# A change to a kernel

A Trainium2 kernel in Tile for eight cores. Each change is traced through the code before it is run; then its result is given, and at the end why.

## The inputs

From the reference program:

~~~python
kernel_name = 'mk_seq_preln_d1_jaxref_r8_93ebb0'
_drawn_inputs = setup_float32
def setup_float32(seed: int=0):
    np.random.seed(seed)
    _w = jnp.asarray
    def _L0_attn_setup():
        import jax, jax.numpy as jnp
        import numpy as np
        from jax import lax
        N_EMBD = 128
        N_HEAD = 16
        HEAD_DIM = N_EMBD // N_HEAD
        EPS = 1e-06
        B, T = (4, 256)
        def _feature_map(x):
            return jax.nn.elu(x) + 1.0
        key = jax.random.key(0)
        ks = jax.random.split(key, 5)
        scale = 1.0 / np.sqrt(N_EMBD)
        return {'x': jax.random.normal(ks[0], (B, T, N_EMBD), jnp.float32), 'W_attn': jax.random.normal(ks[1], (N_EMBD, 3 * N_EMBD), jnp.float32) * scale, 'b_attn': jax.random.normal(ks[2], (3 * N_EMBD,), jnp.float32) * 0.01, 'W_proj': jax.random.normal(ks[3], (N_EMBD, N_EMBD), jnp.float32) * scale, 'b_proj': jax.random.normal(ks[4], (N_EMBD,), jnp.float32) * 0.01}
    _L0_attn_in = _L0_attn_setup()
    def _L0_ffn_setup():
        import jax, jax.numpy as jnp
        import numpy as np
        B, S, D = (4, 256, 128)
        EXP = 4
        H = EXP * D
        E = 8
        TOP_K = 2
        key = jax.random.key(0)
        ks = jax.random.split(key, 8)
        scale1 = 1.0 / np.sqrt(D)
        scale2 = 1.0 / np.sqrt(H)
        x = jax.random.normal(ks[0], (B, S, D), dtype=jnp.float32)
        W1 = jax.random.uniform(ks[1], (E, D, H), jnp.float32, -scale1, scale1)
        b1 = jax.random.uniform(ks[2], (E, H), jnp.float32, -scale1, scale1)
        W2 = jax.random.uniform(ks[3], (E, H, D), jnp.float32, -scale2, scale2)
        b2 = jax.random.uniform(ks[4], (E, D), jnp.float32, -scale2, scale2)
        Wr = jax.random.uniform(ks[5], (D, E), jnp.float32, -scale1, scale1)
        br = jax.random.uniform(ks[6], (E,), jnp.float32, -scale1, scale1)
        return {'input_emb': x, 'W1': W1, 'b1': b1, 'W2': W2, 'b2': b2, 'Wr': Wr, 'br': br}
    _L0_ffn_in = _L0_ffn_setup()
    _d = {'L0_attn_x': _L0_attn_in['x'], 'L0_attn_W_attn': _L0_attn_in['W_attn'], 'L0_attn_b_attn': _L0_attn_in['b_attn'], 'L0_attn_W_proj': _L0_attn_in['W_proj'], 'L0_attn_b_proj': _L0_attn_in['b_proj'], 'L0_ffn_W1': _L0_ffn_in['W1'], 'L0_ffn_b1': _L0_ffn_in['b1'], 'L0_ffn_W2': _L0_ffn_in['W2'], 'L0_ffn_b2': _L0_ffn_in['b2'], 'L0_ffn_Wr': _L0_ffn_in['Wr'], 'L0_ffn_br': _L0_ffn_in['br']}
    _x0 = _d['L0_attn_x']
    _d['L0_attn_x'] = jax.random.normal(jax.random.fold_in(jax.random.key(0), 1), (16, 256, 128), dtype=_x0.dtype)
    del _x0
    return _d
def setup_float32(seed=0):
    import zlib
    import numpy as np
    out = dict(_drawn_inputs(seed))
    spreads = {}
    factors = {'L0_attn_b_attn': 3.594, 'L0_attn_b_proj': 3.761, 'L0_ffn_b1': 3.826, 'L0_ffn_b2': 3.225}
    for name, (base, spread) in spreads.items():
        noise = np.random.default_rng([zlib.crc32(name.encode()), seed]).standard_normal(out[name].shape)
        drawn = base * np.exp(spread * noise) if base else spread * noise
        out[name] = jnp.asarray(drawn.astype(out[name].dtype))
    for name, factor in factors.items():
        out[name] = (out[name] * factor).astype(out[name].dtype)
    return out
def setup_inputs():
    return {k: jnp.asarray(v).astype(jnp.bfloat16) for k, v in setup_float32(0).items()}
~~~

## The kernel

This version passes the check below.

~~~python
import ml_dtypes
import numpy as np
from concourse import bass, mybir
from concourse.libnrt import (
    CoreAddress,
    get_dma_mask_from_physical,
    logical_to_physical_core_id,
)
BF = mybir.dt.bfloat16
F32 = mybir.dt.float32
ACT = mybir.ActivationFunctionType
ALU = mybir.AluOpType
AX = mybir.AxisListType
RANKS = ("core_a", "core_b", "hbm")
C_ID, C_TRI, C_BLK, C_ONE, C_M64, C_RM = 0, 128, 256, 384, 512, 576
C_END = 580
def input_shard_spec():
    return {"L0_attn_x": (RANKS, None, None)}
def _consts():
    c = np.zeros((128, C_END), np.float32)
    p = np.arange(128)
    c[:, C_ID:C_ID + 128] = np.eye(128)
    c[:, C_TRI:C_TRI + 128] = p[:, None] <= p[None, :]
    c[:, C_BLK:C_BLK + 128] = (p[:, None] // 8) == (p[None, :] // 8)
    c[:, C_ONE:C_ONE + 128] = 1.0
    c[:, C_M64:C_M64 + 64] = (p[:, None] % 64) <= np.arange(64)[None, :]
    c[:, C_RM:C_RM + 4] = ((p[:, None] % 32) // 8) == np.arange(4)[None, :]
    return c.astype(ml_dtypes.bfloat16)
def kernel(tc, ins, outs):
    nc = tc.nc
    out = outs[0]
    x = ins["L0_attn_x"]
    PE, V, S, G = nc.tensor, nc.vector, nc.scalar, nc.gpsimd
    with (
        tc.tile_pool(name="w", bufs=1) as wp,
        tc.tile_pool(name="act", bufs=2) as ap,
        tc.tile_pool(name="hp", bufs=4) as hp,
        tc.tile_pool(name="psg", bufs=3, space=bass.MemoryType.PSUM) as psg,
        tc.tile_pool(name="pss", bufs=2, space=bass.MemoryType.PSUM) as pss,
        tc.tile_pool(name="psy", bufs=3, space=bass.MemoryType.PSUM) as psy,
    ):
        xs = [wp.tile([128, 2, 128], BF, name=f"xs{b}") for b in range(2)]
        cst = wp.tile([128, C_END], BF, name="cst")
        wat = wp.tile([128, 384], BF, name="wat")
        wpr = wp.tile([128, 128], BF, name="wpr")
        wr = wp.tile([128, 8], BF, name="wr")
        w1 = [wp.tile([128, 512], BF, name=f"w1_{e}") for e in range(8)]
        w2 = [wp.tile([128, 4, 128], BF, name=f"w2_{e}") for e in range(8)]
        brow = wp.tile([2, 384], BF, name="brow")
        bprow = wp.tile([1, 128], BF, name="bprow")
        brr = wp.tile([1, 8], BF, name="brr")
        b1r = wp.tile([32, 128], BF, name="b1r")
        b2r = wp.tile([8, 128], BF, name="b2r")
        b1t = wp.tile([128, 32], F32, name="b1t")
        eps5 = wp.tile([128, 1], F32, name="eps5")
        eps6 = wp.tile([128, 1], F32, name="eps6")
        neg1 = wp.tile([128, 1], F32, name="neg1")
        one2 = wp.tile([2, 256], BF, name="one2")
        every = wp.tile([128, 8, 4, 128], BF, name="every")
        res = [wp.tile([128, 2, 128], BF, name=f"res{b}") for b in range(2)]
        table = nc.inline_tensor(_consts(), name="own_consts")
        V.memset(eps5[:], 1e-5)
        V.memset(eps6[:], 1e-6)
        V.memset(neg1[:], -1.0)
        V.memset(one2[:], 1.0)
        V.memset(brow[:], 1.0)
        warm = ap.tile([128, 1], F32, name="warm")
        S.activation(warm[:], eps5[:], ACT.Ln, bias=eps5[:])
        for b in range(2):
            nc.sync.dma_start(out=xs[b][:], in_=x[b].rearrange("(n p) d -> p n d", p=128))
        nc.scalar.dma_start(out=cst[:], in_=table[:])
        nc.scalar.dma_start(out=wat[:], in_=ins["L0_attn_W_attn"][:, :])
        nc.gpsimd.dma_start(out=brow[0:1, :], in_=ins["L0_attn_b_attn"].rearrange("(o n) -> o n", o=1))
        nc.gpsimd.dma_start(out=bprow[:], in_=ins["L0_attn_b_proj"].rearrange("(o n) -> o n", o=1))
        nc.sync.dma_start(out=wpr[:], in_=ins["L0_attn_W_proj"][:, :])
        nc.gpsimd.dma_start(out=wr[:], in_=ins["L0_ffn_Wr"][:, :])
        nc.gpsimd.dma_start(out=brr[:], in_=ins["L0_ffn_br"].rearrange("(o n) -> o n", o=1))
        nc.gpsimd.dma_start(out=b1r[:], in_=ins["L0_ffn_b1"].rearrange("e (c p) -> (e c) p", p=128))
        nc.gpsimd.dma_start(out=b2r[:], in_=ins["L0_ffn_b2"][:, :])
        for e in range(8):
            nc.sync.dma_start(out=w1[e][:], in_=ins["L0_ffn_W1"][e])
            nc.sync.dma_start(out=w2[e][:], in_=ins["L0_ffn_W2"][e].rearrange("(c p) d -> p c d", p=128))
        G.memset(every[:], 0.0)
        ident = cst[:, C_ID:C_ID + 128]
        tri = cst[:, C_TRI:C_TRI + 128]
        blk = cst[:, C_BLK:C_BLK + 128]
        ones = cst[:, C_ONE:C_ONE + 128]
        m64 = cst[:, C_M64:C_M64 + 64]
        def layernorm(src, dst, b, tag):
            st = ap.tile([128, 2, 6], F32, name=f"st{tag}")
            mv = ap.tile([128, 2, 2], F32, name=f"mv{tag}")
            ln = ap.tile([128, 2], F32, name=f"ln{tag}")
            rs = ap.tile([128, 2], F32, name=f"rs{tag}")
            for n in range(2):
                V.bn_stats(out=st[:, n, :], in_=src[:, n, :])
                V.bn_aggr(out=mv[:, n, :], in_=st[:, n, :])
            S.activation(ln[:], mv[:, :, 1], ACT.Ln, bias=eps5[:])
            S.activation(rs[:], ln[:], ACT.Exp, scale=-0.5)
            for n in range(2):
                V.tensor_scalar(dst[:, n, :], src[:, n, :], mv[:, n, 0:1], rs[:, n:n + 1], ALU.subtract, ALU.mult)
        def transpose2(src, dst):
            tp = psg.tile([128, 256], BF, name="tp", tag="g")
            for n in range(2):
                PE.transpose(tp[:, n * 128:(n + 1) * 128], src[:, n, :], ident)
            S.activation(dst[:], tp[:], ACT.Copy)
        b1p = psg.tile([128, 32], BF, name="b1p", tag="g")
        PE.transpose(b1p[:], b1r[:], cst[0:32, C_ID:C_ID + 32])
        V.tensor_copy(b1t[:], b1p[:])
        state = {}
        def attention(b):
            xn = ap.tile([128, 2, 128], BF, name="xn")
            layernorm(xs[b], xn, b, "a")
            xt = ap.tile([128, 256], BF, name="xt")
            transpose2(xn, xt)
            def feature(ps, dst, shape, name):
                ex = ap.tile(shape, F32, name=name)
                S.activation(ex[:], ps, ACT.Exp, bias=neg1[:])
                V.scalar_tensor_tensor(dst, ex[:], 1.0, ps, ALU.min, ALU.max)
            qk = psg.tile([128, 512], F32, name="qk", tag="g")
            for j in range(2):
                o = qk[:, j * 256:(j + 1) * 256]
                PE.matmul(o, brow[:, j * 128:(j + 1) * 128], one2[:], start=True, stop=False)
                PE.matmul(o, wat[:, j * 128:(j + 1) * 128], xt[:], start=False, stop=True)
            qkf = ap.tile([128, 512], BF, name="qkf")
            feature(qk[:], qkf[:], [128, 512], "qke")
            qf, kf = qkf[:, 0:256], qkf[:, 256:512]
            kv = psg.tile([128, 2, 256], F32, name="kv", tag="g")
            for n in range(2):
                PE.matmul(kv[:, n, :], one2[:, 0:128], brow[:, 128:384], start=True, stop=False)
                PE.matmul(kv[:, n, :], xt[:, n * 128:(n + 1) * 128], wat[:, 128:384], start=False, stop=True)
            kt = ap.tile([128, 2, 128], BF, name="kt")
            feature(kv[:, :, 0:128], kt[:], [128, 2, 128], "kte")
            vt = ap.tile([128, 2, 128], BF, name="vt")
            vm = ap.tile([128, 2, 4, 128], BF, name="vm")
            G.memset(vm[:], 0.0)
            V.tensor_scalar(vt[:], kv[:, :, 128:256], 1.0, None, ALU.subtract)
            for n in range(2):
                src = kv[:, n, 128:256].rearrange("p (g r j) -> p r g j", g=4, r=4)
                for r in range(4):
                    dst = vm[:, n, r, :].rearrange("p (g r j) -> p r g j", g=4, r=4)
                    G.tensor_copy(dst[:, r], vt[:, n, :].rearrange("p (g r j) -> p r g j", g=4, r=4)[:, r])
            qm = ap.tile([128, 4, 256], BF, name="qm")
            for r in range(4):
                V.tensor_scalar(qm[:, r, :], qf, cst[:, C_RM + r:C_RM + r + 1], None, ALU.mult)
            sc = ap.tile([128, 4, 2, 4, 64], BF, name="sc")
            for g in range(4):
                ps = pss.tile([128, 512], F32, name="ps", tag="s")
                for n in range(2):
                    for c in range(2):
                        t0 = n * 128 + c * 64
                        PE.matmul(
                            ps[64 * c:64 * c + 64, n * 256:(n + 1) * 256],
                            kf[32 * g:32 * g + 32, t0:t0 + 64],
                            qm[32 * g:32 * g + 32, :, t0:t0 + 64],
                            start=True, stop=True, skip_group_check=True,
                            tile_position=(32 * g, 64 * c),
                        )
                V.tensor_tensor(
                    sc[:, g].rearrange("p n r t -> p (n r) t"),
                    ps[:].rearrange("p (a t) -> p a t", t=64),
                    m64.unsqueeze(1).broadcast_to([128, 8, 64]),
                    ALU.mult,
                )
            cd = psg.tile([128, 512], F32, name="cd", tag="g")
            cum, den = cd[:, 0:256], cd[:, 256:512]
            PE.matmul(cum[:, 0:128], kt[:, 0, :], tri, start=True, stop=True)
            PE.matmul(cum[:, 128:256], kt[:, 0, :], ones, start=True, stop=False)
            PE.matmul(cum[:, 128:256], kt[:, 1, :], tri, start=False, stop=True)
            qc = ap.tile([128, 256], BF, name="qc")
            V.tensor_tensor(qc[:], cum, qf, ALU.mult)
            PE.matmul(den, blk, qc[:], start=True, stop=True)
            dl = ap.tile([128, 256], F32, name="dl")
            rd = ap.tile([128, 256], F32, name="rd")
            S.activation(dl[:], den, ACT.Ln, bias=eps6[:])
            S.activation(rd[:], dl[:], ACT.Exp, scale=-1.0)
            sp = psg.tile([128, 3, 128], F32, name="sp", tag="g")
            PE.matmul(sp[:, 0, :], kt[0:64, 0, :], vt[0:64, 0, :], start=True, stop=True)
            PE.matmul(sp[:, 1, :], kt[:, 0, :], vt[:, 0, :], start=True, stop=True)
            PE.matmul(sp[:, 2, :], kt[:, 0, :], vt[:, 0, :], start=True, stop=False)
            PE.matmul(sp[:, 2, :], kt[0:64, 1, :], vt[0:64, 1, :], start=False, stop=True)
            stt = ap.tile([128, 3, 128], BF, name="stt")
            V.tensor_tensor(stt[:], sp[:], blk.unsqueeze(1).broadcast_to([128, 3, 128]), ALU.mult)
            yn = ap.tile([128, 256], BF, name="yn")
            ynv = yn[:].rearrange("p (n c t) -> p c n t", n=2, c=2)
            rdv = rd[:].rearrange("p (n c t) -> p c n t", n=2, c=2)
            for c in range(2):
                yp = psy.tile([128, 2, 64], F32, name="yp", tag="y")
                for n in range(2):
                    ch = 2 * n + c
                    if ch:
                        PE.matmul(yp[:, n, :], stt[:, ch - 1, :], qf[:, ch * 64:ch * 64 + 64],
                                  start=(n == (0 if c else 1)), stop=False, skip_group_check=True)
                for n in range(2):
                    ch = 2 * n + c
                    for g in range(4):
                        for r in range(4):
                            PE.matmul(
                                yp[32 * g:32 * g + 32, n, :],
                                vm[64 * c:64 * c + 64, n, r, 32 * g:32 * g + 32],
                                sc[64 * c:64 * c + 64, g, n, r, :],
                                start=False, stop=(r == 3), skip_group_check=True,
                                tile_position=(64 * c, 32 * g),
                            )
                V.tensor_tensor(ynv[:, c], yp[:], rdv[:, c], ALU.mult)
            xp = psg.tile([128, 2, 128], F32, name="xp", tag="g")
            for n in range(2):
                PE.matmul(xp[:, n, :], one2[0:1, 0:128], bprow[:], start=True, stop=False)
                PE.matmul(xp[:, n, :], ident, xs[b][:, n, :], start=False, stop=False)
                PE.matmul(xp[:, n, :], yn[:, n * 128:(n + 1) * 128], wpr[:], start=False, stop=True)
            x1 = ap.tile([128, 2, 128], F32, name="x1")
            V.tensor_copy(x1[:], xp[:])
            xn2 = ap.tile([128, 2, 128], BF, name="xn2")
            layernorm(x1, xn2, b, "b")
            xt2 = ap.tile([128, 256], BF, name="xt2")
            transpose2(xn2, xt2)
            lg = psg.tile([128, 2, 8], F32, name="lg", tag="g")
            for n in range(2):
                PE.matmul(lg[:, n, :], one2[0:1, 0:128], brr[:], start=True, stop=False)
                PE.matmul(lg[:, n, :], xt2[:, n * 128:(n + 1) * 128], wr[:], start=False, stop=True)
            m8 = ap.tile([128, 2, 8], F32, name="m8")
            df = ap.tile([128, 2, 8], F32, name="df")
            mk = ap.tile([128, 2, 8], F32, name="mk")
            r8 = ap.tile([128, 2, 8], F32, name="r8")
            rb = ap.tile([128, 2, 8], BF, name="rb")
            sm = ap.tile([128, 2], F32, name="sm")
            for n in range(2):
                V.max(m8[:, n, :], lg[:, n, :])
            V.tensor_tensor(df[:], lg[:], m8[:, :, 0:1].broadcast_to([128, 2, 8]), ALU.subtract)
            V.tensor_tensor(mk[:], lg[:], m8[:, :, 1:2].broadcast_to([128, 2, 8]), ALU.is_ge)
            S.activation(df[:], df[:], ACT.Exp)
            V.tensor_tensor(mk[:], mk[:], df[:], ALU.mult)
            V.tensor_reduce(sm[:], mk[:], AX.X, ALU.add)
            V.reciprocal(sm[:], sm[:])
            V.tensor_tensor(r8[:], mk[:], sm[:].unsqueeze(2).broadcast_to([128, 2, 8]), ALU.mult)
            V.tensor_copy(rb[:], r8[:])
            rtp = psg.tile([8, 256], BF, name="rtp", tag="g")
            for n in range(2):
                PE.transpose(rtp[:, n * 128:(n + 1) * 128], rb[:, n, :], ident)
            rt = ap.tile([8, 256], BF, name="rt")
            V.tensor_copy(rt[:], rtp[:])
            bp = psg.tile([128, 2, 128], F32, name="bp", tag="g")
            for n in range(2):
                PE.matmul(bp[:, n, :], rt[:, n * 128:(n + 1) * 128], b2r[:], start=True, stop=True)
            acc = ap.tile([128, 2, 128], F32, name="acc")
            V.tensor_tensor(acc[:], bp[:], x1[:], ALU.add)
            state[b] = (xt2, r8, acc)
        def moe(b):
            xt2, r8, acc = state[b]
            for e in range(8):
                ht = hp.tile([128, 4, 256], BF, name="ht")
                for c2 in range(2):
                    hps = psg.tile([128, 2, 256], F32, name="hps", tag="g")
                    for k in range(2):
                        c = 2 * c2 + k
                        PE.matmul(hps[:, k, :], w1[e][:, c * 128:(c + 1) * 128], xt2[:], start=True, stop=True)
                        bias = b1t[:, e * 4 + c:e * 4 + c + 1]
                        if c == 3:
                            V.tensor_scalar(ht[:, c, :], hps[:, k, :], bias, 0.0, ALU.add, ALU.max)
                        else:
                            S.activation(ht[:, c, :], hps[:, k, :], ACT.Relu, bias=bias)
                yo = psy.tile([128, 2, 128], F32, name="yo", tag="y")
                for n in range(2):
                    for c in range(4):
                        PE.matmul(yo[:, n, :], ht[:, c, n * 128:(n + 1) * 128], w2[e][:, c, :],
                                  start=(c == 0), stop=(c == 3))
                    dst = res[b] if e == 7 else acc
                    V.scalar_tensor_tensor(dst[:, n, :], yo[:, n, :], r8[:, n, e:e + 1], acc[:, n, :],
                                           ALU.mult, ALU.add)
        def send(b, cc, recv):
            for arm in tc.SwitchCoreId([mybir.EngineType.Pool], n=128):
                r = arm.logical % 8
                if r == 0:
                    cc.wait_entry_barrier(synchronizes=[])
                    cc.wait_inc(recv, 4 * 8 + 3 * 16, acquire=[every[:, :, 2 * b:2 * b + 2, :]])
                else:
                    dst = logical_to_physical_core_id(arm.logical - r, arm.node_id_4)
                    to = CoreAddress.from_physical(dst)
                    cc.remote_dma(
                        every[:, r, 2 * b:2 * b + 2, :], res[b][:], remote_sem=recv,
                        pid=to.pnc, routing_id=to.rid,
                        dma_engine_mask=get_dma_mask_from_physical(arm.pa.phys, dst),
                    )
        outv = out.rearrange("(r b) (n p) d -> b p r n d", r=8, p=128)
        attention(0)
        attention(1)
        with tc.collective(replica_groups=[list(range(8))], shared_outs=[every[:]], sems=2) as cc:
            for b in range(2):
                moe(b)
                send(b, cc, cc.sems[b])
                nc.sync.dma_start(out=outv[b, :, 0], in_=res[b][:])
                for r in range(1, 8):
                    eng = nc.sync if r % 2 else nc.scalar
                    eng.dma_start(out=outv[b, :, r], in_=every[:, r, 2 * b:2 * b + 2, :])
~~~

## The check

Each version is built for the chip and then run in the instruction-level simulator with its race detector on. The run must end, and the outputs must be finite and agree with the reference within bounds. A version can fail by a data race, a semaphore race, a deadlock, NaN or inf, wrong values, a read of memory that it has not written, or a refusal by the build. The simulator fills memory that was never written with NaN and refuses most reads of bytes that still belong to an earlier tile. Tile gives a tile its slot at its first write; tiles of one tag take their slots in the order in which the code first writes them, while other ready work may be reordered; a deadlock over slots is found when the kernel is built.

## Change 1, to the kernel above

~~~diff
--- before.py
+++ after.py
@@ -12,18 +12,20 @@
 ALU = mybir.AluOpType
 AX = mybir.AxisListType
 RANKS = ("core_a", "core_b", "hbm")
-C_ID, C_TRI, C_BLK, C_ONE, C_M64, C_RM = 0, 128, 256, 384, 512, 576
-C_END = 580
+C_ID, C_TRI, C_BLK, C_ONE, C_M64, C_NEG, C_RM = 0, 128, 256, 384, 512, 576, 640
+C_END = 644
 def input_shard_spec():
     return {"L0_attn_x": (RANKS, None, None)}
 def _consts():
     c = np.zeros((128, C_END), np.float32)
     p = np.arange(128)
+    t64 = np.arange(64)
     c[:, C_ID:C_ID + 128] = np.eye(128)
     c[:, C_TRI:C_TRI + 128] = p[:, None] <= p[None, :]
     c[:, C_BLK:C_BLK + 128] = (p[:, None] // 8) == (p[None, :] // 8)
     c[:, C_ONE:C_ONE + 128] = 1.0
-    c[:, C_M64:C_M64 + 64] = (p[:, None] % 64) <= np.arange(64)[None, :]
+    c[:, C_M64:C_M64 + 64] = (p[:, None] % 64) <= t64[None, :]
+    c[:, C_NEG:C_NEG + 64] = np.where((p[:, None] % 64) <= t64[None, :], 0.0, -1e38)
     c[:, C_RM:C_RM + 4] = ((p[:, None] % 32) // 8) == np.arange(4)[None, :]
     return c.astype(ml_dtypes.bfloat16)
 def kernel(tc, ins, outs):
@@ -36,57 +38,80 @@
         tc.tile_pool(name="act", bufs=2) as ap,
         tc.tile_pool(name="hp", bufs=4) as hp,
         tc.tile_pool(name="psg", bufs=3, space=bass.MemoryType.PSUM) as psg,
-        tc.tile_pool(name="pss", bufs=2, space=bass.MemoryType.PSUM) as pss,
-        tc.tile_pool(name="psy", bufs=3, space=bass.MemoryType.PSUM) as psy,
+        tc.tile_pool(name="psh", bufs=3, space=bass.MemoryType.PSUM) as psh,
+        tc.tile_pool(name="psy", bufs=2, space=bass.MemoryType.PSUM) as psy,
     ):
+        S.preload_act_table_set("natural_log_exp_and_others")
         xs = [wp.tile([128, 2, 128], BF, name=f"xs{b}") for b in range(2)]
         cst = wp.tile([128, C_END], BF, name="cst")
         wat = wp.tile([128, 384], BF, name="wat")
         wpr = wp.tile([128, 128], BF, name="wpr")
+        wr0 = wp.tile([128, 8], BF, name="wr0")
+        wrb = wp.tile([128, 8], BF, name="wrb")
         wr = wp.tile([128, 8], BF, name="wr")
-        w1 = [wp.tile([128, 512], BF, name=f"w1_{e}") for e in range(8)]
-        w2 = [wp.tile([128, 4, 128], BF, name=f"w2_{e}") for e in range(8)]
+        w1r = [wp.tile([128, 4, 512], BF, name=f"w1r{h}") for h in range(2)]
+        w1b = [wp.tile([128, 4, 512], BF, name=f"w1b{h}") for h in range(2)]
+        w1 = [wp.tile([128, 4, 128], BF, name=f"w1_{e}") for e in range(8)]
+        w2 = [wp.tile([128, 4, 4, 128], BF, name=f"w2_{h}") for h in range(2)]
         brow = wp.tile([2, 384], BF, name="brow")
         bprow = wp.tile([1, 128], BF, name="bprow")
-        brr = wp.tile([1, 8], BF, name="brr")
-        b1r = wp.tile([32, 128], BF, name="b1r")
         b2r = wp.tile([8, 128], BF, name="b2r")
-        b1t = wp.tile([128, 32], F32, name="b1t")
         eps5 = wp.tile([128, 1], F32, name="eps5")
         eps6 = wp.tile([128, 1], F32, name="eps6")
         neg1 = wp.tile([128, 1], F32, name="neg1")
         one2 = wp.tile([2, 256], BF, name="one2")
+        xn2s = [wp.tile([128, 2, 128], BF, name=f"xn2_{b}") for b in range(2)]
+        vms = [wp.tile([128, 2, 4, 128], BF, name=f"vm{b}") for b in range(2)]
         every = wp.tile([128, 8, 4, 128], BF, name="every")
         res = [wp.tile([128, 2, 128], BF, name=f"res{b}") for b in range(2)]
         table = nc.inline_tensor(_consts(), name="own_consts")
+        W1, W2 = ins["L0_ffn_W1"], ins["L0_ffn_W2"]
+        V.memset(brow[:], 1.0)
         V.memset(eps5[:], 1e-5)
         V.memset(eps6[:], 1e-6)
         V.memset(neg1[:], -1.0)
         V.memset(one2[:], 1.0)
-        V.memset(brow[:], 1.0)
-        warm = ap.tile([128, 1], F32, name="warm")
-        S.activation(warm[:], eps5[:], ACT.Ln, bias=eps5[:])
+        for h in range(2):
+            V.memset(w1b[h][96:128], 0.0)
+        V.memset(wrb[:], 0.0)
+        def row(ap1, n):
+            return ap1.rearrange("(o n) -> o n", o=1)
         for b in range(2):
-            nc.sync.dma_start(out=xs[b][:], in_=x[b].rearrange("(n p) d -> p n d", p=128))
+            nc.sync.dma_start(out=xs[b][:], in_=x[b].rearrange("(p n) d -> p n d", n=2))
         nc.scalar.dma_start(out=cst[:], in_=table[:])
         nc.scalar.dma_start(out=wat[:], in_=ins["L0_attn_W_attn"][:, :])
-        nc.gpsimd.dma_start(out=brow[0:1, :], in_=ins["L0_attn_b_attn"].rearrange("(o n) -> o n", o=1))
-        nc.gpsimd.dma_start(out=bprow[:], in_=ins["L0_attn_b_proj"].rearrange("(o n) -> o n", o=1))
+        nc.scalar.dma_start(out=brow[0:1, :], in_=row(ins["L0_attn_b_attn"], 384))
+        nc.scalar.dma_start(out=bprow[:], in_=row(ins["L0_attn_b_proj"], 128))
         nc.sync.dma_start(out=wpr[:], in_=ins["L0_attn_W_proj"][:, :])
-        nc.gpsimd.dma_start(out=wr[:], in_=ins["L0_ffn_Wr"][:, :])
-        nc.gpsimd.dma_start(out=brr[:], in_=ins["L0_ffn_br"].rearrange("(o n) -> o n", o=1))
-        nc.gpsimd.dma_start(out=b1r[:], in_=ins["L0_ffn_b1"].rearrange("e (c p) -> (e c) p", p=128))
+        for h in range(2):
+            es = slice(4 * h, 4 * h + 4)
+            nc.sync.dma_start(out=w1r[h][0:127], in_=W1[es, 0:127].rearrange("e p f -> p e f"))
+            nc.sync.dma_start(out=w1b[h][0:127], in_=W1[es, 127:128].rearrange("e p f -> p e f").broadcast_to([127, 4, 512]))
+            if h == 0:
+                nc.sync.dma_start(out=w1r[0][127:128], in_=ins["L0_ffn_b1"][0:4].rearrange("(o e) f -> o e f", o=1))
+                nc.sync.dma_start(out=w1r[1][127:128], in_=ins["L0_ffn_b1"][4:8].rearrange("(o e) f -> o e f", o=1))
+            nc.sync.dma_start(out=w2[h][:].rearrange("p e c d -> p e (c d)"),
+                              in_=W2[es].rearrange("e (p c) d -> p e (c d)", c=4))
+        nc.gpsimd.dma_start(out=wr0[0:127], in_=ins["L0_ffn_Wr"][0:127, :])
+        nc.gpsimd.dma_start(out=wr0[127:128], in_=row(ins["L0_ffn_br"], 8))
+        nc.gpsimd.dma_start(out=wrb[0:127], in_=ins["L0_ffn_Wr"][127:128, :].broadcast_to([127, 8]))
         nc.gpsimd.dma_start(out=b2r[:], in_=ins["L0_ffn_b2"][:, :])
-        for e in range(8):
-            nc.sync.dma_start(out=w1[e][:], in_=ins["L0_ffn_W1"][e])
-            nc.sync.dma_start(out=w2[e][:], in_=ins["L0_ffn_W2"][e].rearrange("(c p) d -> p c d", p=128))
-        G.memset(every[:], 0.0)
+        for b in range(2):
+            G.memset(vms[b][:], 0.0)
+            G.memset(xn2s[b][:, :, 127:128], 1.0)
+        G.tensor_tensor(wr[:], wr0[:], wrb[:], ALU.subtract)
+        V.memset(every[:], 0.0)
+        def fix_w1(e):
+            h, k = divmod(e, 4)
+            v = "p (q c) -> p c q"
+            G.tensor_tensor(w1[e][:], w1r[h][:, k].rearrange(v, c=4), w1b[h][:, k].rearrange(v, c=4), ALU.subtract)
         ident = cst[:, C_ID:C_ID + 128]
         tri = cst[:, C_TRI:C_TRI + 128]
         blk = cst[:, C_BLK:C_BLK + 128]
         ones = cst[:, C_ONE:C_ONE + 128]
         m64 = cst[:, C_M64:C_M64 + 64]
-        def layernorm(src, dst, b, tag):
+        neg = cst[:, C_NEG:C_NEG + 64]
+        def layernorm(src, dst, tag, w):
             st = ap.tile([128, 2, 6], F32, name=f"st{tag}")
             mv = ap.tile([128, 2, 2], F32, name=f"mv{tag}")
             ln = ap.tile([128, 2], F32, name=f"ln{tag}")
@@ -94,57 +119,63 @@
             for n in range(2):
                 V.bn_stats(out=st[:, n, :], in_=src[:, n, :])
                 V.bn_aggr(out=mv[:, n, :], in_=st[:, n, :])
+            yield
             S.activation(ln[:], mv[:, :, 1], ACT.Ln, bias=eps5[:])
             S.activation(rs[:], ln[:], ACT.Exp, scale=-0.5)
-            for n in range(2):
-                V.tensor_scalar(dst[:, n, :], src[:, n, :], mv[:, n, 0:1], rs[:, n:n + 1], ALU.subtract, ALU.mult)
-        def transpose2(src, dst):
-            tp = psg.tile([128, 256], BF, name="tp", tag="g")
-            for n in range(2):
-                PE.transpose(tp[:, n * 128:(n + 1) * 128], src[:, n, :], ident)
-            S.activation(dst[:], tp[:], ACT.Copy)
-        b1p = psg.tile([128, 32], BF, name="b1p", tag="g")
-        PE.transpose(b1p[:], b1r[:], cst[0:32, C_ID:C_ID + 32])
-        V.tensor_copy(b1t[:], b1p[:])
+            yield
+            for n in range(2):
+                V.tensor_scalar(dst[:, n, 0:w], src[:, n, 0:w], mv[:, n, 0:1], rs[:, n:n + 1], ALU.subtract, ALU.mult)
+            yield
         state = {}
         def attention(b):
             xn = ap.tile([128, 2, 128], BF, name="xn")
-            layernorm(xs[b], xn, b, "a")
+            yield from layernorm(xs[b], xn, "a", 128)
             xt = ap.tile([128, 256], BF, name="xt")
-            transpose2(xn, xt)
-            def feature(ps, dst, shape, name):
-                ex = ap.tile(shape, F32, name=name)
-                S.activation(ex[:], ps, ACT.Exp, bias=neg1[:])
-                V.scalar_tensor_tensor(dst, ex[:], 1.0, ps, ALU.min, ALU.max)
+            tp = psg.tile([128, 256], BF, name="tp", tag="g")
+            for n in range(2):
+                PE.transpose(tp[:, n * 128:(n + 1) * 128], xn[:, n, :], ident)
+            S.activation(xt[:].rearrange("d (p n) -> d n p", n=2), tp[:].rearrange("d (n p) -> d n p", n=2), ACT.Copy)
+            yield
             qk = psg.tile([128, 512], F32, name="qk", tag="g")
             for j in range(2):
                 o = qk[:, j * 256:(j + 1) * 256]
                 PE.matmul(o, brow[:, j * 128:(j + 1) * 128], one2[:], start=True, stop=False)
                 PE.matmul(o, wat[:, j * 128:(j + 1) * 128], xt[:], start=False, stop=True)
+            qke = ap.tile([128, 512], F32, name="qke")
+            S.activation(qke[:], qk[:], ACT.Exp, bias=neg1[:])
+            yield
+            vp = psg.tile([128, 2, 128], F32, name="vp", tag="g")
+            for n in range(2):
+                PE.matmul(vp[:, n, :], one2[0:1, 0:128], brow[0:1, 256:384], start=True, stop=False)
+                PE.matmul(vp[:, n, :], xt[:, n * 128:(n + 1) * 128], wat[:, 256:384], start=False, stop=True)
+            vt = ap.tile([128, 2, 128], BF, name="vt")
+            vm = vms[b]
+            S.activation(vt[:], vp[:], ACT.Copy)
+            for r in range(4):
+                v = "p n (g r j) -> p r n g j"
+                vs = vt[:].rearrange(v, g=4, r=4)[:, r]
+                vd = vm[:, :, r, :].rearrange(v, g=4, r=4)[:, r]
+                G.tensor_copy(vd, vs)
             qkf = ap.tile([128, 512], BF, name="qkf")
-            feature(qk[:], qkf[:], [128, 512], "qke")
             qf, kf = qkf[:, 0:256], qkf[:, 256:512]
-            kv = psg.tile([128, 2, 256], F32, name="kv", tag="g")
-            for n in range(2):
-                PE.matmul(kv[:, n, :], one2[:, 0:128], brow[:, 128:384], start=True, stop=False)
-                PE.matmul(kv[:, n, :], xt[:, n * 128:(n + 1) * 128], wat[:, 128:384], start=False, stop=True)
+            V.scalar_tensor_tensor(qkf[:], qke[:], 1.0, qk[:], ALU.min, ALU.max)
+            yield
+            ktp = psg.tile([128, 2, 128], BF, name="ktp", tag="g")
+            for n in range(2):
+                PE.transpose(ktp[:, n, :], kf[:, n * 128:(n + 1) * 128], ident)
             kt = ap.tile([128, 2, 128], BF, name="kt")
-            feature(kv[:, :, 0:128], kt[:], [128, 2, 128], "kte")
-            vt = ap.tile([128, 2, 128], BF, name="vt")
-            vm = ap.tile([128, 2, 4, 128], BF, name="vm")
-            G.memset(vm[:], 0.0)
-            V.tensor_scalar(vt[:], kv[:, :, 128:256], 1.0, None, ALU.subtract)
-            for n in range(2):
-                src = kv[:, n, 128:256].rearrange("p (g r j) -> p r g j", g=4, r=4)
-                for r in range(4):
-                    dst = vm[:, n, r, :].rearrange("p (g r j) -> p r g j", g=4, r=4)
-                    G.tensor_copy(dst[:, r], vt[:, n, :].rearrange("p (g r j) -> p r g j", g=4, r=4)[:, r])
+            S.activation(kt[:], ktp[:], ACT.Copy)
             qm = ap.tile([128, 4, 256], BF, name="qm")
             for r in range(4):
                 V.tensor_scalar(qm[:, r, :], qf, cst[:, C_RM + r:C_RM + r + 1], None, ALU.mult)
+            yield
             sc = ap.tile([128, 4, 2, 4, 64], BF, name="sc")
-            for g in range(4):
-                ps = pss.tile([128, 512], F32, name="ps", tag="s")
+            def scores(g):
+                ps = psh.tile([128, 512], F32, name="ps", tag="h")
+                on_act = g % 2 == 0
+                if on_act:
+                    PE.matmul(ps[:], ident, neg.unsqueeze(1).broadcast_to([128, 8, 64]),
+                              start=True, stop=False, skip_group_check=True)
                 for n in range(2):
                     for c in range(2):
                         t0 = n * 128 + c * 64
@@ -152,15 +183,21 @@
                             ps[64 * c:64 * c + 64, n * 256:(n + 1) * 256],
                             kf[32 * g:32 * g + 32, t0:t0 + 64],
                             qm[32 * g:32 * g + 32, :, t0:t0 + 64],
-                            start=True, stop=True, skip_group_check=True,
+                            start=not on_act, stop=True, skip_group_check=True,
                             tile_position=(32 * g, 64 * c),
                         )
-                V.tensor_tensor(
-                    sc[:, g].rearrange("p n r t -> p (n r) t"),
-                    ps[:].rearrange("p (a t) -> p a t", t=64),
-                    m64.unsqueeze(1).broadcast_to([128, 8, 64]),
-                    ALU.mult,
-                )
+                if on_act:
+                    S.activation(sc[:, g].rearrange("p n r t -> p (n r t)"), ps[:], ACT.Relu)
+                else:
+                    V.tensor_tensor(
+                        sc[:, g].rearrange("p n r t -> p (n r) t"),
+                        ps[:].rearrange("p (a t) -> p a t", t=64),
+                        m64.unsqueeze(1).broadcast_to([128, 8, 64]),
+                        ALU.mult,
+                    )
+            scores(0)
+            scores(1)
+            yield
             cd = psg.tile([128, 512], F32, name="cd", tag="g")
             cum, den = cd[:, 0:256], cd[:, 256:512]
             PE.matmul(cum[:, 0:128], kt[:, 0, :], tri, start=True, stop=True)
@@ -168,11 +205,17 @@
             PE.matmul(cum[:, 128:256], kt[:, 1, :], tri, start=False, stop=True)
             qc = ap.tile([128, 256], BF, name="qc")
             V.tensor_tensor(qc[:], cum, qf, ALU.mult)
+            yield
+            scores(2)
+            yield
+            scores(3)
+            yield
             PE.matmul(den, blk, qc[:], start=True, stop=True)
             dl = ap.tile([128, 256], F32, name="dl")
             rd = ap.tile([128, 256], F32, name="rd")
             S.activation(dl[:], den, ACT.Ln, bias=eps6[:])
             S.activation(rd[:], dl[:], ACT.Exp, scale=-1.0)
+            yield
             sp = psg.tile([128, 3, 128], F32, name="sp", tag="g")
             PE.matmul(sp[:, 0, :], kt[0:64, 0, :], vt[0:64, 0, :], start=True, stop=True)
             PE.matmul(sp[:, 1, :], kt[:, 0, :], vt[:, 0, :], start=True, stop=True)
@@ -180,47 +223,57 @@
             PE.matmul(sp[:, 2, :], kt[0:64, 1, :], vt[0:64, 1, :], start=False, stop=True)
             stt = ap.tile([128, 3, 128], BF, name="stt")
             V.tensor_tensor(stt[:], sp[:], blk.unsqueeze(1).broadcast_to([128, 3, 128]), ALU.mult)
+            yield
             yn = ap.tile([128, 256], BF, name="yn")
             ynv = yn[:].rearrange("p (n c t) -> p c n t", n=2, c=2)
             rdv = rd[:].rearrange("p (n c t) -> p c n t", n=2, c=2)
+            yps = [psy.tile([128, 2, 64], F32, name="yp", tag="y") for c in range(2)]
             for c in range(2):
-                yp = psy.tile([128, 2, 64], F32, name="yp", tag="y")
                 for n in range(2):
                     ch = 2 * n + c
                     if ch:
-                        PE.matmul(yp[:, n, :], stt[:, ch - 1, :], qf[:, ch * 64:ch * 64 + 64],
+                        PE.matmul(yps[c][:, n, :], stt[:, ch - 1, :], qf[:, ch * 64:ch * 64 + 64],
                                   start=(n == (0 if c else 1)), stop=False, skip_group_check=True)
-                for n in range(2):
-                    ch = 2 * n + c
+            for n in range(2):
+                for r in range(4):
                     for g in range(4):
-                        for r in range(4):
+                        for c in range(2):
                             PE.matmul(
-                                yp[32 * g:32 * g + 32, n, :],
+                                yps[c][32 * g:32 * g + 32, n, :],
                                 vm[64 * c:64 * c + 64, n, r, 32 * g:32 * g + 32],
                                 sc[64 * c:64 * c + 64, g, n, r, :],
                                 start=False, stop=(r == 3), skip_group_check=True,
                                 tile_position=(64 * c, 32 * g),
                             )
-                V.tensor_tensor(ynv[:, c], yp[:], rdv[:, c], ALU.mult)
+            for c in range(2):
+                V.tensor_tensor(ynv[:, c], yps[c][:], rdv[:, c], ALU.mult)
+            yield
             xp = psg.tile([128, 2, 128], F32, name="xp", tag="g")
-            for n in range(2):
-                PE.matmul(xp[:, n, :], one2[0:1, 0:128], bprow[:], start=True, stop=False)
-                PE.matmul(xp[:, n, :], ident, xs[b][:, n, :], start=False, stop=False)
-                PE.matmul(xp[:, n, :], yn[:, n * 128:(n + 1) * 128], wpr[:], start=False, stop=True)
-            x1 = ap.tile([128, 2, 128], F32, name="x1")
-            V.tensor_copy(x1[:], xp[:])
-            xn2 = ap.tile([128, 2, 128], BF, name="xn2")
-            layernorm(x1, xn2, b, "b")
+            ynn = yn[:].rearrange("k (p n) -> k n p", n=2)
+            for n in range(2):
+                PE.matmul(xp[:, n, :], one2[0:1, 0:128], bprow[:], start=(n == 0), stop=False, skip_group_check=True)
+                PE.matmul(xp[:, n, :], ident, xs[b][:, n, :], start=False, stop=False, skip_group_check=True)
+                PE.matmul(xp[:, n, :], ynn[:, n, :], wpr[:], start=False, stop=True, skip_group_check=True)
+            yield
+            xn2 = xn2s[b]
+            yield from layernorm(xp, xn2, "b", 127)
             xt2 = ap.tile([128, 256], BF, name="xt2")
-            transpose2(xn2, xt2)
+            tp = psg.tile([128, 256], BF, name="tp", tag="g")
+            for n in range(2):
+                PE.transpose(tp[:, n * 128:(n + 1) * 128], xn2[:, n, :], ident)
+            S.activation(xt2[:], tp[:], ACT.Copy)
+            r8 = ap.tile([128, 2, 8], F32, name="r8")
+            acc = ap.tile([128, 2, 128], F32, name="acc")
+            state[b] = (xt2, r8, acc, xp)
+            yield
+        def router(b):
+            xt2, r8, acc, xp = state[b]
             lg = psg.tile([128, 2, 8], F32, name="lg", tag="g")
             for n in range(2):
-                PE.matmul(lg[:, n, :], one2[0:1, 0:128], brr[:], start=True, stop=False)
-                PE.matmul(lg[:, n, :], xt2[:, n * 128:(n + 1) * 128], wr[:], start=False, stop=True)
+                PE.matmul(lg[:, n, :], xt2[:, n * 128:(n + 1) * 128], wr[:], start=True, stop=True)
             m8 = ap.tile([128, 2, 8], F32, name="m8")
             df = ap.tile([128, 2, 8], F32, name="df")
             mk = ap.tile([128, 2, 8], F32, name="mk")
-            r8 = ap.tile([128, 2, 8], F32, name="r8")
             rb = ap.tile([128, 2, 8], BF, name="rb")
             sm = ap.tile([128, 2], F32, name="sm")
             for n in range(2):
@@ -228,44 +281,54 @@
             V.tensor_tensor(df[:], lg[:], m8[:, :, 0:1].broadcast_to([128, 2, 8]), ALU.subtract)
             V.tensor_tensor(mk[:], lg[:], m8[:, :, 1:2].broadcast_to([128, 2, 8]), ALU.is_ge)
             S.activation(df[:], df[:], ACT.Exp)
+            yield
             V.tensor_tensor(mk[:], mk[:], df[:], ALU.mult)
             V.tensor_reduce(sm[:], mk[:], AX.X, ALU.add)
             V.reciprocal(sm[:], sm[:])
             V.tensor_tensor(r8[:], mk[:], sm[:].unsqueeze(2).broadcast_to([128, 2, 8]), ALU.mult)
             V.tensor_copy(rb[:], r8[:])
+            yield
             rtp = psg.tile([8, 256], BF, name="rtp", tag="g")
             for n in range(2):
                 PE.transpose(rtp[:, n * 128:(n + 1) * 128], rb[:, n, :], ident)
             rt = ap.tile([8, 256], BF, name="rt")
             V.tensor_copy(rt[:], rtp[:])
-            bp = psg.tile([128, 2, 128], F32, name="bp", tag="g")
-            for n in range(2):
-                PE.matmul(bp[:, n, :], rt[:, n * 128:(n + 1) * 128], b2r[:], start=True, stop=True)
-            acc = ap.tile([128, 2, 128], F32, name="acc")
-            V.tensor_tensor(acc[:], bp[:], x1[:], ALU.add)
-            state[b] = (xt2, r8, acc)
+            yield
+            for n in range(2):
+                PE.matmul(xp[:, n, :], rt[:, n * 128:(n + 1) * 128], b2r[:], start=False, stop=True, skip_group_check=True)
+            S.activation(acc[:], xp[:], ACT.Copy)
+            yield
         def moe(b):
-            xt2, r8, acc = state[b]
-            for e in range(8):
+            xt2, r8, acc, xp = state[b]
+            def up(e):
                 ht = hp.tile([128, 4, 256], BF, name="ht")
                 for c2 in range(2):
-                    hps = psg.tile([128, 2, 256], F32, name="hps", tag="g")
+                    hps = psh.tile([128, 2, 256], F32, name="hps", tag="h")
                     for k in range(2):
-                        c = 2 * c2 + k
-                        PE.matmul(hps[:, k, :], w1[e][:, c * 128:(c + 1) * 128], xt2[:], start=True, stop=True)
-                        bias = b1t[:, e * 4 + c:e * 4 + c + 1]
-                        if c == 3:
-                            V.tensor_scalar(ht[:, c, :], hps[:, k, :], bias, 0.0, ALU.add, ALU.max)
-                        else:
-                            S.activation(ht[:, c, :], hps[:, k, :], ACT.Relu, bias=bias)
+                        PE.matmul(hps[:, k, :], w1[e][:, 2 * c2 + k, :], xt2[:], start=True, stop=True)
+                    dst = ht[:, 2 * c2:2 * c2 + 2, :]
+                    if (2 * e + c2) % 6 == 5:
+                        V.tensor_scalar(dst, hps[:], 0.0, None, ALU.max)
+                    else:
+                        S.activation(dst, hps[:], ACT.Relu)
+                return ht
+            def down(e, ht):
                 yo = psy.tile([128, 2, 128], F32, name="yo", tag="y")
                 for n in range(2):
                     for c in range(4):
-                        PE.matmul(yo[:, n, :], ht[:, c, n * 128:(n + 1) * 128], w2[e][:, c, :],
+                        PE.matmul(yo[:, n, :], ht[:, c, n * 128:(n + 1) * 128], w2[e // 4][:, e % 4, c, :],
                                   start=(c == 0), stop=(c == 3))
                     dst = res[b] if e == 7 else acc
                     V.scalar_tensor_tensor(dst[:, n, :], yo[:, n, :], r8[:, n, e:e + 1], acc[:, n, :],
                                            ALU.mult, ALU.add)
+            ht = up(0)
+            yield
+            for e in range(8):
+                nxt = up(e + 1) if e < 7 else None
+                yield
+                down(e, ht)
+                ht = nxt
+                yield
         def send(b, cc, recv):
             for arm in tc.SwitchCoreId([mybir.EngineType.Pool], n=128):
                 r = arm.logical % 8
@@ -280,14 +343,43 @@
                         pid=to.pnc, routing_id=to.rid,
                         dma_engine_mask=get_dma_mask_from_physical(arm.pa.phys, dst),
                     )
-        outv = out.rearrange("(r b) (n p) d -> b p r n d", r=8, p=128)
-        attention(0)
-        attention(1)
+        outv = out.rearrange("(r b) (p n) d -> b p r n d", r=8, n=2)
+        def store(b):
+            nc.sync.dma_start(out=outv[b, :, 0], in_=res[b][:])
+            for r in range(1, 8):
+                nc.sync.dma_start(out=outv[b, :, r], in_=every[:, r, 2 * b:2 * b + 2, :])
+        def step(gen, k=1):
+            for _ in range(k):
+                if next(gen, gen) is gen:
+                    return False
+            return True
+        def weave(main, side, k=1):
+            alive = True
+            while step(main):
+                if alive:
+                    alive = step(side, k)
+            while alive:
+                alive = step(side, k)
+        LAG = 3
+        a0, a1 = attention(0), attention(1)
+        step(a0, LAG)
+        for e in range(8):
+            fix_w1(e)
+        while step(a0):
+            step(a1)
         with tc.collective(replica_groups=[list(range(8))], shared_outs=[every[:]], sems=2) as cc:
-            for b in range(2):
-                moe(b)
-                send(b, cc, cc.sems[b])
-                nc.sync.dma_start(out=outv[b, :, 0], in_=res[b][:])
-                for r in range(1, 8):
-                    eng = nc.sync if r % 2 else nc.scalar
-                    eng.dma_start(out=outv[b, :, r], in_=every[:, r, 2 * b:2 * b + 2, :])
+            m0 = moe(0)
+            step(m0)
+            rt0 = router(0)
+            weave(rt0, a1)
+            def rest():
+                yield from a1
+                yield from router(1)
+            weave(m0, rest(), 2)
+            send(0, cc, cc.sems[0])
+            store(0)
+            m1 = moe(1)
+            while step(m1):
+                pass
+            send(1, cc, cc.sems[1])
+            store(1)
~~~

### Trace

1. Hunks in order.
- Constants: `C_NEG` adds 64 columns of 0/-1e38, and `C_RM` moves to 640.
- Pools: tag "g" 3, new tag "h" 3, tag "y" 2.
- Weights: W1, Wr and their biases are folded into `w1`, `wr`; `vms` and `xn2s` become persistent; `every` is cleared by `V`.
- Token layout is `(p n)` on input and output.
- `attention`, `router` and `moe` become generators; K is transposed by PE; even-g scores are masked through PE and Relu; `yps` covers both c; `xp` lives until the router ends.
- The driver weaves the generators; all stores are on sync.

2. PSUM space. 3 + 3 + 2 = 8 banks, and no tile exceeds 2 KiB: `ps` is 512 fp32, `hps` 2×256 fp32, `xp` 256 fp32. The space fits exactly. SBUF growth is some 20 KiB for `w1r`/`w1b`, from a total far below the limit.

3. Bias folding. Does dropping feature 127 keep the product? The normalised row has no affine and sums to zero, so x127 = -sum of the others, and row p becomes W[p]-W[127]. `xn2s[b][:, :, 127:128]` is 1.0, and `layernorm(xp, xn2, "b", 127)` writes 0:127 only, so row 127 carries the bias. Row 127 of `w1r` is b1 (both DMAs issue under `h == 0`). Row 127 of `w1b` is zero from `V.memset(w1b[h][96:128], 0.0)`, and the DMA then overwrites rows 96-126, an overlap that Tile orders. `wr0`/`wrb` do the same. Every byte is written before `fix_w1` or the `wr` subtract. The cost is one extra bf16 rounding of the weights, of the size of the existing rounding of `xn2`. A near tie in top-2 may flip, a small residual risk.

4. Hidden order. `"p (q c) -> p c q"` puts hidden 4q+c at `w1[e][:, c, q]`; `"e (p c) d -> p e (c d)"` puts hidden row 4p+c at `w2[h][p, e, c]`. `down` uses chunk c of `ht` with chunk c of `w2[e // 4][:, e % 4]`. These agree for e=0, 4 and 7 (h=1, k=3).

5. Token order. `xs` holds token 2p+n. The transposed `tp` is n-major; the copy writes it through `"d (p n) -> d n p"`, so `xt` is in token order as the causal masks need. `yn` is in token order, and `ynn` takes every second column, so `xp[p, n]` is token 2p+n, matching `xs[b][:, n, :]`. `outv` uses `(p n)`. The permutation is undone consistently.

6. Features. The bias in `qk` carries +1 from the second row of `brow`; exp(ps-1), min 1, max ps gives elu+1. `vp` uses `brow[0:1, 256:384]` with K=1, so no +1 enters and the old subtraction is rightly gone. `kt` is the transpose of `kf` per 128-token block. GpSimd reads only `vt` in SBUF. `vms` is zeroed once, and each batch has its own.

7. Even-g masking. The first matmul writes neg[m,t] to all 512 columns with `start=True`, which sets all bits of that bank. The four score matmuls have `start=not on_act` = False and add. A masked element is about -1e38 + s, finite in bf16 and fp32, and Relu gives 0. Unmasked scores are sums of positive features, so Relu keeps them. Do the row tiles collide in the bank? All four use row 32g; the preceding full-height matmul occupies every row group, and the Trainium skill's TensorE page says matmuls start and complete in program order. No two distinct partial row tiles share this bank.

8. `yps`. c=0 opens with n=1 `start=True`, clearing the whole bank; n=0 then finds clear bits, overwrites at r=0 and accumulates at r=1..3. c=1 opens at n=0 and its n=1 also finds clear bits. Interleaved c=0 and c=1 use row tiles 0 and 64, but `yps[0]` and `yps[1]` are different banks, which the PSUM rule about row tiles requires. Tag "y" has two slots, both taken here and freed by the `ynv` multiplies.

9. `xp`. n=0 with `start=(n == 0)` clears the bank; n=1 overwrites on clear bits and then adds. Later the router adds `rt`×`b2r` with `start=False`: bits of all 256 columns are still set, since no start touches that bank while the tile lives. The sum is x1 plus gated b2, copied to `acc`. VectorE reads of `xp` come earlier, and Tile tracks the write-after-read.

10. Can "g" deadlock with `xp` held? Attention has 19 yields. After `LAG = 3`, trip i runs a0 step 3+i and a1 step i, i=1..16. First writes run: tp0, qk0, vp0, ktp0, tp1, qk1, cd0, vp1, ktp1, cd1, sp0, xp0, sp1, xp1, tp0 again, lg0, rtp0, tp1 again, lg1, rtp1. At vp1 the live set is cd0, qk1, vp1: three; qk1 ends with its max and cd0 with den, needing no later "g" tile. At xp1 the holders are xp0 and xp1, leaving one slot. Each later tile is read out by one or a few operations that need no second "g" tile: tp0 by its copy, lg0 by the router's V ops, rtp0 by `rt`. xp0 frees after rtp0, xp1 after rtp1. No cycle appears.

11. "h" and "ht". `up(e+1)` precedes `down(e)`, with at most two `ht` live of 4 slots. `hps` is freed by Relu, with no dependence on a later tile. `down(0)` runs after `weave(rt0, a1)`, so `acc` and `r8` exist. `rest` has its few steps consumed within the 16 yields of `m0`; `state[1]` exists before `m1`'s first step.

12. Clearing `every`. Originally GpSimd cleared it on the queue that later meets the barrier; now `V.memset(every[:], 0.0)` does. Could a remote write land first? `shared_outs=[every[:]]` names these bytes to the collective, and the memset is traced before it, so the dependency belongs to that declaration and not to the Pool queue. Its internals are left out. The counts 4*8+3*16 and the acquire slice are unchanged; one send per b remains, with its own semaphore.

13. Stores on sync: store(0) may hold sync until the receive, but moe(1) needs no later sync DMA, so no cycle arises. The 127-partition broadcasts give about 508 runs per DMA, far under 65,535.

14. Operands: `V.tensor_scalar` with max 0 on `hps`, `bn_stats` from PSUM, and strided bf16 SBUF writes by ACT each have at most one PSUM input and 4-byte PSUM data, except bf16 transposes of contiguous even runs. Relu and Copy are in every table set.

15. Weighing. No certain fault was found. The riskiest new access is the late accumulation into `xp`, closed by `start=(n == 0)` together with `start=False` in the router. Residual risks are the rounding of folded router weights and the moved clear of `every`. The forecast is that it will pass.

Verdict before the run: it passes the check (chance of passing: 80 in 100).

### Result

The version passed the check.

## Why change 1 passed

A near version read memory that it had not written, or went out of bounds:

~~~text
concourse.bass_interp.WorkerFailure: Worker process crashed during simulation: 1 (exit code 1), 2 (exit code 1), 3 (exit code 1), 4 (exit code 1), 5 (exit code 1), 6 (exit code 1), 7 (exit code 1), 8 (exit code 1)
Worker 1 raised RuntimeError: Attempt to read data for sbuf tensor acc_606 (id: 96) accessed memory that's uninitialized
(The other workers' errors are in this exception's `raised`, and on stderr.)
~~~

From that version to this one:

~~~diff
--- before.py
+++ after.py
@@ -252,7 +252,7 @@
             ynn = yn[:].rearrange("k (p n) -> k n p", n=2)
             for n in range(2):
-                PE.matmul(xp[:, n, :], one2[0:1, 0:128], bprow[:], start=True, stop=False)
-                PE.matmul(xp[:, n, :], ident, xs[b][:, n, :], start=False, stop=False)
-                PE.matmul(xp[:, n, :], ynn[:, n, :], wpr[:], start=False, stop=True)
+                PE.matmul(xp[:, n, :], one2[0:1, 0:128], bprow[:], start=(n == 0), stop=False, skip_group_check=True)
+                PE.matmul(xp[:, n, :], ident, xs[b][:, n, :], start=False, stop=False, skip_group_check=True)
+                PE.matmul(xp[:, n, :], ynn[:, n, :], wpr[:], start=False, stop=True, skip_group_check=True)
             yield
             xn2 = xn2s[b]
@@ -373,11 +373,13 @@
             rt0 = router(0)
             weave(rt0, a1)
-            weave(m0, a1)
+            def rest():
+                yield from a1
+                yield from router(1)
+            weave(m0, rest(), 2)
             send(0, cc, cc.sems[0])
             store(0)
             m1 = moe(1)
-            step(m1)
-            weave(router(1), m1)
-            weave(m1, m1)
+            while step(m1):
+                pass
             send(1, cc, cc.sems[1])
             store(1)
~~~

The near version broke on the order in which the woven generators are traced, because `down` reads `acc` and the router writes it last, with `S.activation(acc[:], xp[:], ACT.Copy)`. Here `weave(m0, rest(), 2)` runs `router(1)` during `moe(0)`. `weave` drains its side generator before returning, and only then is `m1` stepped. For batch 0, `weave(rt0, a1)` likewise ends before `down(0)`.

The near version had `step(m1)` and `weave(router(1), m1)` in place of this. The router has 4 yields. Its first step is followed by `up(1)`. Its second, which writes `r8`, is followed by `down(0)`, whose `scalar_tensor_tensor` takes `acc[:, n, :]`. The copy into `acc` comes only in the fourth step. The message names `acc_606` as uninitialized. No instruction is named, but the tile is batch 1's: batch 0's order is the same in both versions, and there `weave(rt0, a1)` writes `acc` before `down(0)`. The rule comes from the code and the message: Tile orders accesses by their traced order, so a read traced ahead of its write has no writer to wait for.

The near version also had `start=True` for both n of `xp`. By the PSUM page, n=1 then clears n=0's bits, and the router's late bias sum overwrites n=0. No run shows that effect; `start=(n == 0)` removes it.

On a chip. No chip run of this version is shown, and a pass in the simulator leaves that open.

The trace in hindsight. The forecast was right. Step 11 decided it: `down(0)` comes after the router, and `router(1)` finishes before `m1` starts. Recounted, `a1` is already exhausted in `weave(rt0, a1)`, and `router(1)`'s 4 yields at k=2 end by the third trip of `m0`. Step 9 closes the other risk in the differing lines.

One number is false. Step 2 says "some 20 KiB for `w1r`/`w1b`"; four tiles of 4,096 bytes per partition make 16 KiB. The 19 yields, the 16 trips and the 508 runs are correct.

Step 12 rested on left-out collective internals. The pass settles, for the simulator only, the doubts about the moved clear of `every` and the rounding of the folded router weights.

To carry over. When a kernel's phases become generators that a driver interleaves, step the driver by hand and check that every buffer's first write is traced before its first read. Where a PSUM tile gains a late accumulation, check which earlier matmul in that bank clears its bits.
